# A change to a kernel

A Trainium2 kernel in raw Bass. Each change is traced through the code before it is run; then its result is given, and at the end why.

## The inputs

From the reference program:

~~~python
kernel_name = 'mk_seq_postln_d1_jaxref_r8_49c300'
~~~

The reference program's inputs, by name, type and shape:

~~~text
L0_attn_x: float32 [32, 256, 128]
L0_attn_wq: float32 [128, 128]
L0_attn_wk: float32 [128, 128]
L0_attn_wv: float32 [128, 128]
L0_attn_wo: float32 [128, 128]
L0_attn_bo: float32 [128]
L0_ffn_w1_w: float32 [512, 128]
L0_ffn_w1_s: float32 [512]
L0_ffn_w2_w: float32 [512, 128]
L0_ffn_w2_s: float32 [512]
L0_ffn_h1_w: float32 [512, 512]
L0_ffn_h1_s: float32 [512]
L0_ffn_h2_w: float32 [512, 512]
L0_ffn_h2_s: float32 [512]
L0_ffn_w3_w: float32 [128, 512]
L0_ffn_w3_s: float32 [128]
~~~

## The kernel

This version passes the check below. Parts that the changes do not touch are left out, as marked.

~~~python
from contextlib import ExitStack
import numpy as np
import concourse.bass as bass
from concourse import mybir
F32 = mybir.dt.float32
F32R = mybir.dt.float32r
BF16 = mybir.dt.bfloat16
ACT = mybir.ActivationFunctionType
ALU = mybir.AluOpType
AX_X = mybir.AxisListType.X
AX_XY = mybir.AxisListType.XY
P = 128
BATCH = 32
SEQ = 256
D = 128
HEADS = 16
DH = D // HEADS
BLK = SEQ // P
HALF = HEADS // 2
GROUP = 4
VCOLS = 32
# ... lines 22 to 24 left out
CB = CHUNK // P
CHUNKS = BATCH * SEQ // CHUNK
EPS = 1e-5
# ... lines 28 to 42 stand in the diff
def wait(eng, sem, value):
    if not isinstance(value, int) or value > 0:
        eng.wait_ge(sem, value)
def wait_apart(eng, sem, value, passed):
    wait(eng, sem, value)
# ... lines 48 to 56 stand in the diff
    return b * HEADS + before + 1
def live(index, count):
    return not isinstance(index, int) or 0 <= index < count
def drive(eng, step, first, loop_from, loop_to, last, unroll):
    for t in range(first, loop_from):
# ... lines 62 to 65 left out
    for t in range(loop_to, last + 1):
        step(t, t % 2)
class Carried:
    def __init__(self, nc, ctx):
        def sb(name, shape, dt=F32):
            return ctx.enter_context(nc.sbuf_tensor(name, shape, dt))
        def sem(name):
            return ctx.enter_context(nc.semaphore(name))
        self.id_sb = sb("id_sb", [P, P])
        self.minus_half = sb("minus_half", [P, CB])
        self.x_in = sb("x_in", [P, CB, D])
        self.x_parts = sb("x_parts", [P, 2, CHUNK], F32R)
# ... lines 78 to 82 left out
        self.res = [sb(f"res{i}", [P, BLK, D]) for i in range(2)]
# ... lines 84 to 92 left out
def norm_x1(nc, pool, b, par, carried, passed):
    mv = carried.meanvar[par]
    vareps, rstd = carried.vareps, carried.rstd
    wait_apart(pool, carried.stats_done, (b + 1) * BLK, passed)
    nc.gpsimd.tensor_scalar(vareps[:], mv[:, :, 1], EPS, None, ALU.add).then_inc(carried.eps_done, 1)
    wait(pool, carried.eps_done, b + 2)
    nc.gpsimd.tensor_tensor(rstd[:], vareps[:], carried.minus_half[:, 0:BLK], ALU.pow).then_inc(carried.rstd_done, 1)
    wait(pool, carried.rstd_done, b + 1)
    wait_apart(pool, carried.x1_stored, (b - 1) * DMA, passed)
    for a in range(BLK):
        ins = nc.gpsimd.tensor_scalar(carried.x1_sb[par][:, a, :], carried.res[par][:, a, :], mv[:, a, 0:1],
                                      rstd[:, a:a + 1], ALU.subtract, ALU.mult)
    ins.then_inc(carried.x1_done, 1)
def load_chunk(sp, x1_dram, c, dst, signal):
    for n in range(CHUNK // SEQ):
        sp.dma_start(dst[:, n * BLK:(n + 1) * BLK, :],
                     x1_dram.rearrange("(c n) p a d -> c p n a d", n=CHUNK // SEQ)[c, :, n, :, :]).then_inc(signal, DMA)
def attention(nc, wts, x, xT, wqT, wkT, wvT, woT, bo, qscale, ident, eye, corner, rows, x1_dram, qk_dram, raw_w, scales,
              carried):
    slope = slopes()
    with ExitStack() as ctx:
        def sb(name, shape, dt=F32):
            return ctx.enter_context(nc.sbuf_tensor(name, shape, dt))
        def sem(name):
            return ctx.enter_context(nc.semaphore(name))
# ... lines 118 to 124 stand in the diff
        bo_sb = sb("bo_sb", [P, D])
        qscale_sb = sb("qscale_sb", [P, D])
        eye_f = sb("eye_f", [P, 2, P])
# ... lines 128 to 134 stand in the diff
        xT_sb = [sb(f"xT_sb{i}", [P, SEQ]) for i in range(2)]
# ... lines 136 to 145 stand in the diff
        ones = sb("ones", [P, VCOLS])
        raw = sb("raw", [P, RAW_BUFS, HID])
        ps_a = [ctx.enter_context(nc.psum_tensor(f"ps_a{i}", [P, 512], F32)) for i in range(3)]
        ps_b = [ctx.enter_context(nc.psum_tensor(f"ps_b{i}", [P, 512], F32)) for i in range(2)]
        ps_o = ctx.enter_context(nc.psum_tensor("ps_o", [P, 2, SEQ], F32))
        ps_m = [ctx.enter_context(nc.psum_tensor(f"ps_m{i}", [P, 512], F32)) for i in range(2)]
        passed = {e: sem(f"passed_{e}") for e in ("sp", "dve", "pool")}
        qk_const_landed = sem("qk_const_landed")
        const_landed = sem("const_landed")
        const_set, wq_scaled = sem("const_set"), sem("wq_scaled")
        rows_landed = sem("rows_landed")
# ... lines 157 to 168 stand in the diff
        o_turned, recip_done, normed = sem("o_turned"), sem("recip_done"), sem("normed")
        oT_done, oT_copied = sem("oT_done"), sem("oT_copied")
        wo_done, res_done = sem("wo_done"), sem("res_done")
# ... lines 172 to 176 left out
        for (hi, lo), src in zip(wts, raw_w):
            kt, n = src.shape[1:]
            for a in range(0, kt, HID // n):
                pieces.append(tuple(w[:, a:a + HID // n, :] for w in (hi, lo, src)))
# ... lines 181 to 189 left out
        STEPS = dict(first=-2, loop_from=3, loop_to=BATCH - 3, last=BATCH + 1, unroll=2)
        FIRST = STEPS["first"]
        block = ctx.enter_context(nc.Block())
        @block.sync
        def _(sp):
            sp.dma_start(xT_sb[0][:], xT[0]).then_inc(xT_landed, DMA)
            for dst, src in ((wq_sb, wqT), (qscale_sb, qscale), (wk_sb, wkT)):
                sp.dma_start(dst[:], src).then_inc(qk_const_landed, DMA)
            sp.dma_start(rows_sb, rows).then_inc(rows_landed, DMA)
            for dst, src in ((eye_f, eye), (corner_f, corner), (id_sb, ident), (wv_sb, wvT), (wo_sb, woT), (bo_sb, bo)):
                sp.dma_start(dst[:], src).then_inc(const_landed, DMA)
            sp.wait_ge(xT_landed, DMA)
            sp.dma_start(xT_sb[1][:], xT[1]).then_inc(xT_landed, DMA)
            sp.dma_start(x_sb[0][:], x[0].rearrange("(a p) d -> p a d", p=P)).then_inc(x_landed, DMA)
            def stack(b, par, hf):
# ... lines 205 to 232 stand in the diff
                    max_rows(t, s, 1)
                if live(t - 3, BATCH):
                    wait_apart(sp, x1_done, t - 2, passed["sp"])
# ... lines 236 to 247 stand in the diff
                        sp.wait_ge(rows_laid[s], 2)
                    stack(t + 2, s, 0)
                if live(t + 1, BATCH):
                    max_rows(t + 1, 1 - s, 0)
                if live(t + 1, BATCH) and live(t, BATCH):
                    wait_apart(sp, xb_done, t, passed["sp"])
                    wait_apart(sp, x_landed, (t + 1) * DMA, passed["sp"])
                    sp.dma_start(x_sb[1 - s][:], x[t + 1].rearrange("(a p) d -> p a d", p=P)).then_inc(x_landed, DMA)
                if isinstance(t, int) and t == BATCH - 2:
# ... lines 257 to 260 left out
                if isinstance(t, int) and t == BATCH:
# ... lines 262 to 266 left out
        def _(pe):
# ... lines 268 to 272 left out
            def score_exp(b, par, k, kb):
                h = k ^ 1
                g, j = h % GROUPS, h // GROUPS
                rows_of = slice(g * TILE, g * TILE + KB)
                pe.matmul(ps_b[k % 2][:, kb * SEQ:(kb + 1) * SEQ], k_stack[par][rows_of, j, kb * P:(kb + 1) * P],
                          q_stack[par][rows_of, j, :], start=(kb == 0), stop=False, skip_group_check=True)
            def add_corner(ps, g, turned, sub):
                rows_of = slice(g * TILE, (g + 1) * TILE)
                out = ps[:].rearrange("p (b c) -> p b c", c=P)[:, 0:4:3, sub * TILE:(sub + 1) * TILE]
                return pe.matmul(out, eye_sb[rows_of, sub, :], corner_sb[rows_of, 2 * turned + sub, :, :], start=False,
                                 stop=True, skip_group_check=True)
            def scores(t, s, k):
                in_a, in_b = live(t + 1, BATCH), live(t, BATCH)
                if in_a:
                    if k % HALF == 0:
                        wait(pe, stacked[k // HALF], (t + 2) * GROUPS * DMA)
# ... lines 289 to 295 stand in the diff
                        score_max(t + 1, 1 - s, k, half)
                    if in_b:
                        score_exp(t, s, k, half)
                for sub in range(2):
                    if in_a:
                        mm_a = add_corner(ps_a[A_BANK[k]], k % GROUPS, 0, sub)
                    if in_b:
                        mm_b = add_corner(ps_b[k % 2], (k ^ 1) % GROUPS, 1, sub)
                if in_a:
                    mm_a.then_inc(scores_a, 1)
                if in_b:
                    mm_b.then_inc(scores_b, 1)
# ... lines 308 to 332 stand in the diff
                    pe.wait_ge(const_set, 2)
                if isinstance(t, int) and t == BATCH:
                    pe.wait_ge(carried.xin_landed, CHUNK // SEQ * DMA)
                    pe.wait_ge(max_done, BATCH * HEADS)
                    for a in range(CB):
                        mm = pe.transpose(ps_a[0][:, a * P:(a + 1) * P], carried.x_in[:, a, :], id_sb[:])
# ... lines 339 to 392 stand in the diff
            pe.wait_ge(lo_marked, 1)
            pe.wait_ge(exp_done, BATCH * HEADS)
# ... lines 395 to 415 stand in the diff
                        h = k ^ 1
                        wait(act, scores_b, t * HEADS + k + 1)
                        if k % GROUP == 0:
# ... lines 419 to 449 stand in the diff
                            nc.scalar.activation(pieces[n][0], raw_piece(n), ACT.Copy).then_inc(raw_hi, 1)
                    if isinstance(t, int) and t == FIRST and k == 15:
                        lay_rows(1)
# ... lines 453 to 456 left out
        def _(dve):
            def lay_rows(i):
                nc.vector.tensor_copy(qk_stack[i][:, 0, :, :], rows_sb[:, 0, :].unsqueeze(1).broadcast_to([P, HG, SEQ])
                                      ).then_inc(rows_laid[i], 1)
            def lay_constants():
# ... lines 462 to 479 stand in the diff
                    dve.wait_ge(carried.x_hi, 1)
                    nc.vector.tensor_tensor(carried.x_parts[:, 1, :], ps_a[0][:], carried.x_parts[:, 0, :].bitcast(F32),
                                            ALU.subtract).then_inc(carried.x_lo, 1)
                    dve.wait_ge(lo_seen, N_PIECES)
                    nc.vector.tensor_scalar(has_lo[:], lo_max[:], 0.0, None, ALU.not_equal).then_inc(lo_marked, 1)
                for k in range(HEADS):
                    if live(t + 1, BATCH):
                        if k % HALF == 0:
                            wait(dve, mT_done, (t + 1) * 2 + k // HALF - 1)
                        wait_apart(dve, scores_a, (t + 1) * HEADS + k + 1, passed["dve"])
# ... lines 490 to 498 stand in the diff
                        nc.vector.tensor_tensor(res[s][:].rearrange("p a d -> p (a d)"), ps_m[1][:, 0:BLK * D],
                                                xb_sb[s][:].rearrange("p a d -> p (a d)"), ALU.add).then_inc(res_done, 1)
# ... lines 501 to 518 stand in the diff
                            dve.wait_ge(raw_hi, n + 1)
                            nc.vector.tensor_tensor(lo, raw_piece(n), hi.bitcast(F32), ALU.subtract).then_inc(raw_split, 1)
                        for n in pieces_of(t, k - 3):
# ... lines 522 to 524 left out
                    if isinstance(t, int) and t == FIRST and k == 0:
                        lay_rows(0)
                    if isinstance(t, int) and t == FIRST and k == 7:
                        lay_constants()
                    if isinstance(t, int) and t == FIRST and k == 15:
                        lay_rows(1)
            dve.wait_ge(qk_const_landed, N_QK_CONST * DMA)
            nc.vector.tensor_tensor(wqs_sb[:], wq_sb[:], qscale_sb[:], ALU.mult).then_inc(wq_scaled, 1)
# ... lines 533 to 537 left out
        def _(pool):
            for i in range(2):
                nc.gpsimd.memset(v_aug[i][:, :, :, DH + 1:VCOLS], 0.0).then_inc(v_laid, 1)
                nc.gpsimd.memset(v_aug[i][:, :, :, DH:DH + 1], 1.0).then_inc(v_laid, 1)
# ... lines 542 to 561 stand in the diff
    with ExitStack() as ctx:
        def sb(name, shape, dt=F32):
            return ctx.enter_context(nc.sbuf_tensor(name, shape, dt))
        def sem(name):
            return ctx.enter_context(nc.semaphore(name))
        id_sb, minus_half, sc, sc3, x_in = carried.id_sb, carried.minus_half, carried.sc, carried.sc3, carried.x_in
        xh, xl = (carried.x_parts[:, i, :] for i in range(2))
        xin_landed, xT_done, x_hi, x_lo = carried.xin_landed, carried.xT_done, carried.x_hi, carried.x_lo
        x_res = sb("x_res", [P, CB, D])
# ... lines 571 to 577 left out
        res = sb("res_f", [P, CB, D])
# ... lines 579 to 585 left out
        ps_y = ctx.enter_context(nc.psum_tensor("ps_y", [P, 512], F32))
        ps_x = ctx.enter_context(nc.psum_tensor("ps_x", [P, 512], F32))
        passed = {e: sem(f"passed2_{e}") for e in ("sp", "dve", "pool")}
# ... lines 589 to 594 left out
        res_done, bn_done, stats_done = sem("res2_done"), sem("bn2_done"), sem("stats2_done")
# ... lines 596 to 603 left out
        def _(sp):
            def step(c, s):
                if live(c - 1, CHUNKS):
                    wait_apart(sp, res_done, c - 1, passed["sp"])
                    load_chunk(sp, x1_dram, c - 1, x_res, xres_landed)
                if live(c - 2, CHUNKS):
                    wait_apart(sp, out_done, c - 1, passed["sp"])
                    for n in range(NB):
                        sp.dma_start(out_c[c - 2, :, n, :, :], y_out[:, n * BLK:(n + 1) * BLK, :]).then_inc(out_stored, DMA)
                if live(c + 3, CHUNKS):
                    wait_apart(sp, xT_done, c + 3, passed["sp"])
# ... lines 615 to 626 left out
        def _(pe):
            def product(ps, o, wh, wl, ah, al, kt, ready=None):
                for k in range(kt):
# ... lines 630 to 636 left out
                    mm = pe.matmul(ps[:], w_hi, a_lo, start=False, stop=(k == kt - 1))
                return mm
            def step(c, s, lows):
# ... lines 640 to 644 left out
                if live(c - 1, CHUNKS):
                    wait(pe, res_done, c - 1)
# ... lines 647 to 656 left out
                if live(c + 2, CHUNKS):
                    wait(pe, xin_landed, (c + 3) * NB * DMA)
                    wait(pe, x_lo, c + 2)
                    for a in range(CB):
                        mm = pe.transpose(ps_x[:, a * P:(a + 1) * P], x_in[:, a, :], id_sb[:])
                    mm.then_inc(xT_done, 1)
                if live(c - 1, CHUNKS):
                    wait(pe, y_copied, c)
                    for a in range(CB):
                        mm = pe.transpose(ps_y[:, a * P:(a + 1) * P], y_sb[:, a * P:(a + 1) * P], id_sb[:])
                    mm.then_inc(y_turned, 1)
# ... lines 668 to 683 left out
        def _(act):
# ... lines 685 to 693 left out
            def step(c, s):
                if live(c, CHUNKS):
                    gelus(c, 0, l2_done, g2h, (l3_done, c * KT), (g3_lo, (c - 1) * KT), gelu2_done)
                for o in range(KT):
# ... lines 698 to 702 left out
                    if o == 1 and live(c - 1, CHUNKS):
                        wait(act, l4_done, c)
                        wait(act, y_turned, c - 1)
                        nc.scalar.activation(y_sb[:], ps_y[:], ACT.Copy, scale=sc3[:, 0:1]).then_inc(y_copied, 1)
                if live(c + 2, CHUNKS):
                    wait(act, xT_done, c + 3)
                    wait(act, up_in, (c + 2) * KT)
                    nc.scalar.activation(xh, ps_x[:], ACT.Copy).then_inc(x_hi, 1)
# ... lines 711 to 715 left out
        def _(dve):
            def lows(c, hi, lo, done, signal):
                for o in range(KT):
                    wait(dve, done, c * KT + o + 1)
                    nc.vector.tensor_tensor(lo[:, o, :], gelu_f[:, o, :], hi[:, o, :].bitcast(F32),
                                            ALU.subtract).then_inc(signal, 1)
            def normalise(c):
                wait(dve, rstd_done, c + 1)
                wait(dve, out_stored, c * NB * DMA)
                wait_apart(dve, stats_done, (c + 1) * CB, passed["dve"])
                for a in range(CB):
                    ins = nc.vector.tensor_scalar(y_out[:, a, :], res[:, a, :], meanvar[:, a, 0:1],
                                                  rstd[:, a:a + 1], ALU.subtract, ALU.mult)
                ins.then_inc(out_done, 1)
            def step(c, s):
# ... lines 731 to 734 left out
                if live(c + 1, CHUNKS):
# ... lines 736 to 744 left out
                    for i in range(KT + 1):
# ... lines 746 to 749 left out
                        if i > 0:
                            wait(dve, g1_hi, n)
                            nc.vector.tensor_tensor(g1l[:, i - 1, :], gate_f[:, i - 1, :], g1h[:, i - 1, :].bitcast(F32),
                                                    ALU.subtract).then_inc(g1_lo, 1)
                if live(c + 2, CHUNKS):
                    wait(dve, x_hi, c + 3)
                    nc.vector.tensor_tensor(xl, ps_x[:], xh.bitcast(F32), ALU.subtract).then_inc(x_lo, 1)
                if live(c - 1, CHUNKS):
# ... lines 758 to 760 left out
                    nc.vector.tensor_tensor(res[:].rearrange("p a d -> p (a d)"), ps_y[:],
                                            x_res[:].rearrange("p a d -> p (a d)"), ALU.add).then_inc(res_done, 1)
                if live(c, CHUNKS):
                    lows(c, g3h, g3l, gelu3_done, g3_lo)
                if live(c - 1, CHUNKS):
                    wait(dve, res_done, c)
                    for a in range(CB):
                        nc.vector.bn_stats(bn6[:, a, :], res[:, a, :]).then_inc(bn_done, 1)
                    wait_apart(dve, bn_done, c * CB, passed["dve"])
# ... lines 770 to 773 left out
            normalise(CHUNKS - 1)
        @block.gpsimd
        def _(pool):
            norm_x1(nc, pool, BATCH - 1, (BATCH - 1) % 2, carried, passed["pool"])
            def step(c, s):
                if live(c - 1, CHUNKS):
                    wait(pool, out_done, c - 1)
                    wait_apart(pool, stats_done, c * CB, passed["pool"])
                    nc.gpsimd.tensor_scalar(vareps[:], meanvar[:, :, 1], EPS, None, ALU.add).then_inc(eps_done, 1)
                    wait(pool, eps_done, c)
                    nc.gpsimd.tensor_tensor(rstd[:], vareps[:], minus_half[:], ALU.pow).then_inc(rstd_done, 1)
# ... lines 785 to 791 stand in the diff
            wts.append(tuple(ctx.enter_context(nc.sbuf_tensor(f"{name}_{part}", [P, kt, n], F32R)) for part in ("hi", "lo")))
        scales = [a[n] for n in ("w1_s", "w2_s", "h1_s", "h2_s", "w3_s")]
        carried = Carried(nc, ctx)
        raw_w = [a[n].rearrange("(k p) n -> p k n", p=P) for n in ("w1T", "w2T", "h1T", "h2T", "w3T")]
        attention(nc, wts, a["x"], a["xT"], a["wqT"], a["wkT"], a["wvT"], a["woT"], a["bo"], a["qscale"], a["ident"],
                  a["eye"], a["corner"], a["rows"], x1_dram, qk_dram, raw_w, scales, carried)
        ffn(nc, wts, x1_dram, out, carried)
def bias_rows():
    pos = np.arange(SEQ, dtype=np.float32)
    sub = np.arange(SEQ) // TILE
    first = (sub < 2).astype(np.float32)
    second = 1.0 - first
    sign_first = np.array([-1.0, 1.0, 1.0, 1.0], np.float32)[sub]
    sign_second = np.array([-1.0, -1.0, -1.0, 1.0], np.float32)[sub]
    pairs = [(first * pos, sign_first), (second * pos, sign_second), (-first, sign_first * pos), (-second, sign_second * pos)]
    rows = np.zeros((P, 2, SEQ), np.float32)
    for g in range(GROUPS):
        for r, (query, key) in enumerate(pairs):
            rows[g * TILE + STACK + r, 0], rows[g * TILE + STACK + r, 1] = query, key
        rows[g * TILE + MROW:g * TILE + KB, 1] = 1.0
    return rows
def shape_constants():
    i = np.arange(TILE, dtype=np.float32)
    above = -2.0 * np.maximum(i[None, :] - i[:, None], 0.0)
    corner = np.zeros((GROUPS, TILE, 2, 2, TILE), np.float32)
    corner[:, :, 0, 0], corner[:, :, 0, 1] = above, above.T
    corner[:, :, 1, 0], corner[:, :, 1, 1] = above.T, above
    eye = np.eye(P, dtype=np.float32).reshape(2, TILE, P).transpose(1, 0, 2)
    qscale = np.tile(1.0 / (np.array(slopes()).reshape(HG, GROUPS).T.reshape(-1) * np.sqrt(float(DH))), DH).astype(np.float32)
    return {
        "qscale": np.broadcast_to(qscale, (P, D)),
        "ident": np.eye(P, dtype=np.float32),
        "eye": np.concatenate([eye] * GROUPS, 0),
# ... lines 825 to 830 stand in the diff
    import concourse.bacc as bacc
    from concourse.bass_utils import run_bass_kernel_spmd
# ... lines 833 to 840 stand in the diff
        **shape_constants(),
    }
    nc = bacc.Bacc("TRN2", target_bir_lowering=False, num_devices=1)
    arrays, operands = {}, {}
    for name, value in laid.items():
        value = np.ascontiguousarray(value)
        arrays[f"in_{name}"] = value
        operands[name] = nc.dram_tensor(f"in_{name}", value.shape, mybir.dt.from_np(value.dtype), kind="ExternalInput").ap()
    out = nc.dram_tensor("out_0", (BATCH, SEQ, D), F32, kind="ExternalOutput").ap()
# ... lines 850 to 852 left out
~~~

## The check

Each version is built for the chip and then run in the instruction-level simulator with its race detector on. The run must end, and the outputs must be finite and agree with the reference within bounds. A version can fail by a data race, a semaphore race, a deadlock, NaN or inf, wrong values, a read of memory that it has not written, or a refusal by the build. The simulator fills memory that was never written with NaN and refuses most reads of bytes that still belong to an earlier tile.

## Change 1, to the kernel above

~~~diff
--- before.py
+++ after.py
@@ -28,15 +28,20 @@
 RAW_BUFS = 4
 N_PIECES = 11
 DMA = 16
-STACK = 3 * DH
+PARTS = 3
+TERMS = 6
+STACK = TERMS * DH
 GROUPS = 2
 TILE = P // GROUPS
 HG = HEADS // GROUPS
 HH = HG // 2
-KA = 33
+KA = STACK + 4
 MROW = KA
-KB = KA + 2
-QH, QL, KH, KL = range(4)
+KB = KA + PARTS
+OCOLS = VCOLS // 2
+SLOTS = BLK * HEADS
+SPILLS = (("q", slice(0, 3), (0, 1, 2)), ("q", slice(3, 5), (0, 1)), ("q", slice(5, 6), (0,)),
+          ("k", slice(0, 3), 0), ("k", slice(3, 5), 1), ("k", slice(5, 6), 2))
 def slopes():
     start = 2.0 ** (-2.0 ** (-(np.log2(HEADS) - 3)))
     return [float(np.float32(start * start ** i)) for i in range(HEADS)]
@@ -48,9 +53,10 @@
     if not isinstance(value, int):
         eng.sem_inc(passed, 1)
 PV_AT = (5, 9, 13)
-PE_AT = {"last pv": 1, "turn max 1": 1, "wo": 1, "qk": 5, "turn o 0": 5, "turn max 0": 9, "turn o 1": 9, "v": 13, "turn norm": 13}
-ACT_AT = {"max hi 1": 1, "copy o 1": 2, "qk hi": 6, "max hi 0": 9, "copy o 0": 10, "v": 13, "oT": 14}
-DVE_AT = {"max lo 1": 2, "res": 3, "stats": 4, "qk lo": 6, "norm": (7, 11), "max lo 0": 10}
+LAST_PV = 1
+def packed(h):
+    j, g = divmod(h, GROUP)
+    return j // 2 * HALF + g * 2 + j % 2
 A_BANK = [1 if h == 3 else (h - 4) % HEADS % 3 for h in range(HEADS)]
 def a_released(b, h):
     before = [g for g in range(h - HEADS, h) if A_BANK[g % HEADS] == A_BANK[h]][-1]
@@ -118,7 +124,6 @@
         id_sb, res, meanvar, x1_sb, lo_max, has_lo = (carried.id_sb, carried.res, carried.meanvar, carried.x1_sb,
                                                       carried.lo_max, carried.has_lo)
         rows_sb = carried.x_in.rearrange("p a d -> p (a d)").rearrange("p (n t) -> p n t", n=2)
-        qk_sb = carried.x_parts.rearrange("p n (b t) -> p (n b) t", b=2)
         stats_done, x1_done, x1_stored = carried.stats_done, carried.x1_done, carried.x1_stored
         wq_sb, wk_sb, wv_sb, wo_sb = (sb(n, [P, D]) for n in ("wq_sb", "wk_sb", "wv_sb", "wo_sb"))
         wqs_sb = sb("wqs_sb", [P, D])
@@ -128,7 +133,9 @@
         eye_sb = sb("eye_sb", [P, 2, P], BF16)
         corner_f = sb("corner_f", [P, 4, TILE])
         corner_sb = sb("corner_sb", [P, 4, BLK, TILE], BF16)
-        qk_stack = [sb(f"qk_stack{i}", [P, 2, HG, SEQ], F32R) for i in range(2)]
+        qk_sb = sb("qk_sb", [P, PARTS, 2, SEQ], BF16)
+        qk_rest = sb("qk_rest", [P, 2, SEQ])
+        qk_stack = [sb(f"qk_stack{i}", [P, 2, HG, SEQ], BF16) for i in range(2)]
         q_stack, k_stack = ([tile[:, n, :, :] for tile in qk_stack] for n in range(2))
         probs = sb("probs", [P, HALF, BLK * SEQ])
         v_aug = [sb(f"v_aug{i}", [P, BLK, HEADS, VCOLS]) for i in range(2)]
@@ -136,10 +143,10 @@
         x_sb = [sb(f"x_sb{i}", [P, BLK, D]) for i in range(2)]
         xb_sb = [sb(f"xb_sb{i}", [P, BLK, D]) for i in range(2)]
         negmax = sb("negmax", [P, 2, GROUPS, HH, BLK])
-        mrow_hi = [sb(f"mrow_hi{i}", [BLK * HALF, P], F32R) for i in range(2)]
-        mrow_lo = [sb(f"mrow_lo{i}", [BLK * HALF, P], F32R) for i in range(2)]
-        o_sb = sb("o_sb", [P, HEADS // GROUP, SEQ])
-        recip = sb("recip", [P, BLK, HEADS])
+        mrow = [[sb(f"mrow{i}_{r}", [BLK * HALF, P], BF16) for r in range(PARTS)] for i in range(2)]
+        mrest = [sb(f"mrest{i}", [BLK * HALF, P]) for i in range(2)]
+        o_sb = sb("o_sb", [P, 2, SEQ])
+        recip = sb("recip", [P, SLOTS])
         o_norm = sb("o_norm", [P, BLK, D])
         oT_sb = sb("oT_sb", [P, SEQ])
         bn6 = sb("bn6", [P, BLK, 6])
@@ -157,12 +164,14 @@
         rows_laid = [sem(f"rows_laid{i}") for i in range(2)]
         v_laid = sem("v_laid")
         xT_landed, x_landed = sem("xT_landed"), sem("x_landed")
-        qk_done, qk_hi, qk_lo = sem("qk_done"), sem("qk_hi"), sem("qk_lo")
+        qk_done, qk_first, qk_left = sem("qk_done"), sem("qk_first"), sem("qk_left")
+        qk_second, qk_split = sem("qk_second"), sem("qk_split")
         spilled = sem("spilled")
         stacked = [sem(f"stacked{i}") for i in range(2)]
         v_done, v_copied = sem("v_done"), sem("v_copied")
         scores_a, max_done = sem("scores_a"), sem("max_done")
-        mT_done, m_hi, m_lo = sem("mT_done"), sem("m_hi"), sem("m_lo")
+        mT_done, m_first, m_left = sem("mT_done"), sem("m_first"), sem("m_left")
+        m_second, m_split = sem("m_second"), sem("m_split")
         m_landed = [sem(f"m_landed{i}") for i in range(2)]
         scores_b, exp_done = sem("scores_b"), sem("exp_done")
         pv_done, o_copied = sem("pv_done"), sem("o_copied")
@@ -205,28 +214,32 @@
                 half = slice(hf * HH * SEQ, (hf + 1) * HH * SEQ)
                 src = qk_dram[par].rearrange("n r d (g j) t -> g (r d) n (j t)", g=GROUPS)
                 for g in range(GROUPS):
-                    dst = qk_stack[par][g * TILE:g * TILE + STACK, :, :, :].bitcast(F32).rearrange("p n j t -> p n (j t)")
+                    dst = qk_stack[par][g * TILE:g * TILE + STACK, :, :, :].rearrange("p n j t -> p n (j t)")
                     sp.dma_start(dst[:, :, half], src[g, :, :, half]).then_inc(stacked[hf], DMA)
             def spill(par):
-                src = qk_sb.bitcast(F32)
-                flat = qk_dram[par].rearrange("n r d h t -> (d h) (n r) t")
-                sp.dma_start(flat[:, 1:5, :], src).then_inc(spilled, DMA)
-                sp.dma_start(flat[:, 0:6:5, :], src[:, QH:KL:KH, :]).then_inc(spilled, DMA)
+                for side, slots, part in SPILLS:
+                    n = "qk".index(side)
+                    dst = qk_dram[par, n].rearrange("r d h t -> (d h) r t")[:, slots, :]
+                    if isinstance(part, tuple):
+                        src = qk_sb[:, 0:len(part), n, :]
+                    else:
+                        src = qk_sb[:, part, n, :].unsqueeze(1).broadcast_to([P, slots.stop - slots.start, SEQ])
+                    sp.dma_start(dst, src).then_inc(spilled, DMA)
             def max_rows(b, par, hf):
-                wait_apart(sp, m_lo, b * 2 + hf + 1, passed["sp"])
-                for r, src in enumerate((mrow_hi[hf], mrow_lo[hf])):
+                wait_apart(sp, m_split, b * 2 + hf + 1, passed["sp"])
+                for r in range(PARTS):
                     for g in range(GROUPS):
                         row = g * TILE + MROW + r
                         dst = q_stack[par][row:row + 1, hf * HH:(hf + 1) * HH, :]
-                        sp.dma_start(dst.bitcast(F32).rearrange("p h (b q) -> p (h b) q", b=BLK),
-                                     src[g * HH * BLK:(g + 1) * HH * BLK, :].bitcast(F32)).then_inc(m_landed[hf], DMA)
+                        sp.dma_start(dst.rearrange("p h (b q) -> p (h b) q", b=BLK),
+                                     mrow[hf][r][g * HH * BLK:(g + 1) * HH * BLK, :]).then_inc(m_landed[hf], DMA)
             def step(t, s):
                 if live(t, BATCH) and live(t + 2, BATCH):
                     wait_apart(sp, v_done, t + 1, passed["sp"])
                     wait_apart(sp, xT_landed, (t + 2) * DMA, passed["sp"])
                     sp.dma_start(xT_sb[s][:], xT[t + 2]).then_inc(xT_landed, DMA)
                 if live(t + 1, BATCH):
-                    wait_apart(sp, spilled, (t + 2) * 2 * DMA, passed["sp"])
+                    wait_apart(sp, spilled, (t + 2) * len(SPILLS) * DMA, passed["sp"])
                     wait_apart(sp, scores_b, t * HEADS, passed["sp"])
                     stack(t + 1, 1 - s, 1)
                 if live(t, BATCH):
@@ -236,12 +249,12 @@
                     wait_apart(sp, x1_stored, (t - 3) * DMA, passed["sp"])
                     sp.dma_start(x1_dram[t - 3], x1_sb[1 - s][:]).then_inc(x1_stored, DMA)
                 if live(t + 2, BATCH):
-                    wait_apart(sp, qk_lo, t + 3, passed["sp"])
+                    wait_apart(sp, qk_split, t + 3, passed["sp"])
                     if live(t, BATCH):
                         wait_apart(sp, stacked[0], (t + 1) * GROUPS * DMA, passed["sp"])
                         wait_apart(sp, stacked[1], (t + 1) * GROUPS * DMA, passed["sp"])
                     spill(s)
-                    wait_apart(sp, spilled, (t + 3) * 2 * DMA, passed["sp"])
+                    wait_apart(sp, spilled, (t + 3) * len(SPILLS) * DMA, passed["sp"])
                     if live(t, BATCH):
                         wait_apart(sp, scores_b, t * HEADS + HALF, passed["sp"])
                     if isinstance(t, int) and t < 0:
@@ -289,7 +302,7 @@
                     wait(pe, max_done, a_released(t + 1, k))
                 if in_b:
                     if k % HALF == 0:
-                        wait(pe, m_landed[k // HALF], (t + 1) * 2 * GROUPS * DMA)
+                        wait(pe, m_landed[k // HALF], (t + 1) * PARTS * GROUPS * DMA)
                     wait(pe, exp_done, t * HEADS + k - 1)
                 for half in range(BLK):
                     if in_a:
@@ -308,25 +321,26 @@
             def pv(b, par, j):
                 if j == 0:
                     wait(pe, v_copied, b + 1)
+                    wait(pe, o_copied, b)
                 wait(pe, exp_done, b * HEADS + GROUP * (j + 1))
-                if j % 2 == 0:
-                    wait(pe, o_copied, b * 2 + j // 2)
+                pack, side = divmod(j, 2)
+                v_flat = v_aug[par].rearrange("p b h c -> p b (h c)")
                 for kb in range(BLK):
                     for g in range(GROUP):
                         h = j * GROUP + g
-                        mm = pe.matmul(ps_o[VCOLS * g:VCOLS * (g + 1), j % 2, :],
-                                       v_aug[par][:, kb, h, :], probs[:, h % HALF, kb * SEQ:(kb + 1) * SEQ],
-                                       start=(kb == 0), stop=(kb == BLK - 1), skip_group_check=True)
+                        first = packed(h) * VCOLS - side * OCOLS
+                        mm = pe.matmul(ps_o[VCOLS * g:VCOLS * (g + 1), pack, :],
+                                       v_flat[:, kb, first:first + VCOLS], probs[:, h % HALF, kb * SEQ:(kb + 1) * SEQ],
+                                       start=(side == 0 and kb == 0), stop=(side == 1 and kb == BLK - 1),
+                                       skip_group_check=True)
                 mm.then_inc(pv_done, 1)
-            def turn_max(b, hf):
+            def turn_max(ps, b, hf):
                 wait(pe, max_done, b * HEADS + (hf + 1) * HALF)
-                pe.transpose(ps_m[0][0:BLK * HALF, 0:P], negmax[:, hf, :, :, :].rearrange("p g h a -> p (g h a)"),
+                pe.transpose(ps[0:BLK * HALF, 0:P], negmax[:, hf, :, :, :].rearrange("p g h a -> p (g h a)"),
                              id_sb[:]).then_inc(mT_done, 1)
-            def turn_o(b, qb):
-                wait(pe, o_copied, b * 2 + 2)
-                for j in range(HEADS // GROUP):
-                    mm = pe.transpose(ps_m[1][:, j * P:(j + 1) * P], o_sb[:, j, qb * P:(qb + 1) * P], id_sb[:])
-                mm.then_inc(o_turned, 1)
+            def project(t, s, n, w):
+                return pe.matmul(ps_m[0][:, n * SEQ:(n + 1) * SEQ], w[:], xT_sb[s][:], start=True, stop=True,
+                                 skip_group_check=True)
             def step(t, s):
                 if isinstance(t, int) and t == FIRST + 1:
                     pe.wait_ge(const_landed, N_CONST * DMA)
@@ -339,54 +353,53 @@
                     mm.then_inc(carried.xT_done, 1)
                 for k in range(HEADS):
                     scores(t, s, k)
-                    if k == PE_AT["turn max 1"] and live(t, BATCH):
-                        wait(pe, v_copied, t + 1)
-                        turn_max(t, 1)
-                    if k == PE_AT["wo"] and live(t - 2, BATCH):
+                    if k == 1 and live(t, BATCH):
+                        wait(pe, qk_left, min(t + 2, BATCH) if isinstance(t, int) else t + 2)
+                        turn_max(ps_m[0], t, 1)
+                    if k == 1 and live(t - 2, BATCH):
                         wait(pe, oT_copied, t - 1)
                         for qb in range(BLK):
                             mm = pe.matmul(ps_m[1][:, qb * D:(qb + 1) * D], oT_sb[:, qb * P:(qb + 1) * P], wo_sb[:],
                                            start=True, stop=True)
                         mm.then_inc(wo_done, 1)
-                    if k == PE_AT["qk"] and live(t + 2, BATCH):
+                    if k == 5 and live(t - 1, BATCH):
+                        wait(pe, o_copied, t)
+                        wait(pe, res_done, t - 1)
+                        for qb in range(BLK):
+                            for j in range(2):
+                                mm = pe.transpose(ps_m[1][:, (qb * 2 + j) * P:(qb * 2 + j + 1) * P],
+                                                  o_sb[:, j, qb * P:(qb + 1) * P], id_sb[:])
+                        mm.then_inc(o_turned, 1)
+                    if k == 5 and live(t + 2, BATCH):
                         wait(pe, xT_landed, (t + 3) * DMA)
                         if live(t, BATCH):
-                            wait(pe, m_lo, t * 2 + 2)
+                            wait(pe, m_left, t * 2 + 2)
                         else:
-                            wait(pe, qk_lo, t + 2)
+                            wait(pe, qk_left, t + 2)
                         if isinstance(t, int) and t == FIRST:
                             pe.wait_ge(wq_scaled, 1)
-                        for n, w in enumerate((wqs_sb, wk_sb)):
-                            mm = pe.matmul(ps_m[0][:, n * SEQ:(n + 1) * SEQ], w[:], xT_sb[s][:], start=True, stop=True)
-                        mm.then_inc(qk_done, 1)
-                    if k == PE_AT["turn o 0"] and live(t - 1, BATCH):
-                        if live(t - 2, BATCH):
-                            wait(pe, res_done, t - 1)
-                        turn_o(t - 1, 0)
-                    if k == PE_AT["turn max 0"] and live(t + 1, BATCH):
-                        if live(t + 2, BATCH):
-                            wait(pe, qk_lo, t + 3)
-                        else:
-                            wait(pe, m_lo, t * 2 + 2)
-                        turn_max(t + 1, 0)
-                    if k == PE_AT["turn o 1"] and live(t - 1, BATCH):
-                        wait(pe, normed, (t - 1) * 2 + 1)
-                        turn_o(t - 1, 1)
-                    if k == PE_AT["v"] and live(t + 1, BATCH):
+                        project(t, s, 0, wqs_sb)
+                    if k == 9 and live(t + 1, BATCH):
+                        wait(pe, normed, t)
                         wait(pe, xT_landed, (t + 2) * DMA)
-                        wait(pe, m_lo, (t + 1) * 2 + 1)
                         for tb in range(BLK):
-                            mm = pe.matmul(ps_m[0][:, tb * D:(tb + 1) * D], xT_sb[1 - s][:, tb * P:(tb + 1) * P], wv_sb[:],
-                                           start=True, stop=True)
+                            mm = pe.matmul(ps_m[1][:, SEQ + tb * D:SEQ + (tb + 1) * D], xT_sb[1 - s][:, tb * P:(tb + 1) * P],
+                                           wv_sb[:], start=True, stop=True, skip_group_check=True)
                         mm.then_inc(v_done, 1)
-                    if k == PE_AT["turn norm"] and live(t - 1, BATCH):
-                        wait(pe, normed, (t - 1) * 2 + 2)
+                        turn_max(ps_m[1], t + 1, 0)
+                    if k == 13 and live(t - 1, BATCH):
+                        wait(pe, normed, t)
+                        if live(t + 1, BATCH):
+                            wait(pe, v_copied, t + 2)
+                            wait(pe, m_left, (t + 1) * 2 + 1)
                         for qb in range(BLK):
                             mm = pe.transpose(ps_m[1][:, qb * P:(qb + 1) * P], o_norm[:, qb, :], id_sb[:])
                         mm.then_inc(oT_done, 1)
+                    if k == 13 and live(t + 2, BATCH):
+                        project(t, s, 1, wk_sb).then_inc(qk_done, 1)
                     if k in PV_AT and live(t, BATCH):
                         pv(t, s, PV_AT.index(k))
-                    if k == PE_AT["last pv"] and live(t - 1, BATCH):
+                    if k == LAST_PV and live(t - 1, BATCH):
                         pv(t - 1, 1 - s, 3)
             drive(pe, step, **STEPS)
             pe.wait_ge(ones_set, 1)
@@ -395,21 +408,16 @@
             pe.matmul(ps_b[0][0:VCOLS, 0:N_PIECES], ones[:], has_lo[:], start=True, stop=True).then_inc(lo_counted, 1)
         @block.scalar
         def _(act):
-            def max_hi(b, hf):
+            def max_first(ps, b, hf):
                 wait(act, mT_done, b * 2 + hf + 1)
-                wait(act, m_landed[hf], b * 2 * GROUPS * DMA)
-                nc.scalar.activation(mrow_hi[hf][:], ps_m[0][0:BLK * HALF, 0:P], ACT.Copy).then_inc(m_hi, 1)
-            def copy_o(b, hf):
-                wait(act, pv_done, b * 4 + hf * 2 + 2)
-                wait(act, o_turned, b * 2)
-                nc.scalar.activation(o_sb[:, 2 * hf:2 * hf + 2, :], ps_o[:], ACT.Copy).then_inc(o_copied, 1)
+                wait(act, m_landed[hf], b * PARTS * GROUPS * DMA)
+                nc.scalar.activation(mrow[hf][0][:], ps[0:BLK * HALF, 0:P], ACT.Copy).then_inc(m_first, 1)
             def lay_rows(i):
                 nc.scalar.activation(qk_stack[i][:, 1, :, :], rows_sb[:, 1, :].unsqueeze(1).broadcast_to([P, HG, SEQ]),
                                      ACT.Copy).then_inc(rows_laid[i], 1)
             def step(t, s):
                 if isinstance(t, int) and t == BATCH:
                     act.wait_ge(carried.xT_done, 1)
-                    act.wait_ge(spilled, BATCH * 2 * DMA)
                     nc.scalar.activation(carried.x_parts[:, 0, :], ps_a[0][:], ACT.Copy).then_inc(carried.x_hi, 1)
                 for k in range(HEADS):
                     if live(t, BATCH):
@@ -419,31 +427,29 @@
                             wait(act, pv_done, t * 4 + k // GROUP - 1)
                         nc.scalar.activation(probs[:, h % HALF, :], ps_b[k % 2][:], ACT.Exp,
                                              scale=slope[h]).then_inc(exp_done, 1)
-                    if k == ACT_AT["max hi 1"] and live(t, BATCH):
-                        max_hi(t, 1)
-                    if k == ACT_AT["copy o 1"] and live(t - 1, BATCH):
-                        copy_o(t - 1, 1)
-                    if k == ACT_AT["qk hi"] and live(t + 2, BATCH):
-                        wait(act, qk_done, t + 3)
-                        wait(act, spilled, (t + 2) * 2 * DMA)
-                        nc.scalar.activation(qk_sb[:, QH:KL:KH, :], ps_m[0][:].rearrange("p (n t) -> p n t", n=2),
-                                             ACT.Copy).then_inc(qk_hi, 1)
-                    if k == ACT_AT["max hi 0"] and live(t + 1, BATCH):
-                        max_hi(t + 1, 0)
-                    if k == ACT_AT["copy o 0"] and live(t, BATCH):
-                        copy_o(t, 0)
-                    if k == ACT_AT["v"] and live(t + 1, BATCH):
-                        wait(act, v_done, t + 2)
+                    if k == 1 and live(t, BATCH):
+                        max_first(ps_m[0], t, 1)
+                    if k == 2 and live(t - 1, BATCH):
+                        wait(act, pv_done, t * 4)
+                        wait(act, o_turned, t - 1)
+                        nc.scalar.activation(o_sb[:], ps_o[:], ACT.Copy).then_inc(o_copied, 1)
+                    if k == 9 and live(t + 1, BATCH):
+                        max_first(ps_m[1], t + 1, 0)
                         wait(act, pv_done, t * 4)
                         if isinstance(t, int) and t < 1:
                             act.wait_ge(v_laid, 4)
                         nc.scalar.activation(v_aug[1 - s][:, :, :, 0:DH],
-                                             ps_m[0][:, 0:BLK * D].rearrange("p (a h d) -> p a h d", a=BLK, d=DH),
+                                             ps_m[1][:, SEQ:SEQ + BLK * D].rearrange("p (a h d) -> p a h d", a=BLK, d=DH),
                                              ACT.Copy).then_inc(v_copied, 1)
-                    if k == ACT_AT["oT"] and live(t - 1, BATCH):
+                    if k == 13 and live(t - 1, BATCH):
                         wait(act, oT_done, t)
                         wait(act, wo_done, t - 1)
                         nc.scalar.activation(oT_sb[:], ps_m[1][:, 0:SEQ], ACT.Copy).then_inc(oT_copied, 1)
+                    if k == 13 and live(t + 2, BATCH):
+                        wait(act, qk_done, t + 3)
+                        wait(act, spilled, (t + 2) * len(SPILLS) * DMA)
+                        nc.scalar.activation(qk_sb[:, 0, :, :], ps_m[0][:].rearrange("p (n t) -> p n t", n=2),
+                                             ACT.Copy).then_inc(qk_first, 1)
                     if isinstance(t, int):
                         for n in pieces_of(t, k):
                             act.wait_ge(raw_landed[n % RAW_BUFS], (n // RAW_BUFS + 1) * DMA)
@@ -462,18 +468,19 @@
                 dve.wait_ge(const_landed, N_CONST * DMA)
                 nc.vector.tensor_copy(eye_sb[:], eye_f[:]).then_inc(const_set, 1)
                 nc.vector.tensor_copy(corner_sb[:], corner_f[:].unsqueeze(2).broadcast_to([P, 4, BLK, TILE])).then_inc(const_set, 1)
-            def max_lo(b, hf):
-                wait(dve, m_hi, b * 2 + hf + 1)
-                nc.vector.tensor_tensor(mrow_lo[hf][:], ps_m[0][0:BLK * HALF, 0:P], mrow_hi[hf][:].bitcast(F32),
-                                        ALU.subtract).then_inc(m_lo, 1)
-            def normalise(b, qb):
-                quad = ps_m[1][:].rearrange("p (h c) -> p h c", c=VCOLS)
-                wait(dve, o_turned, b * 2 + qb + 1)
-                nc.vector.reciprocal(recip[:, qb, :], quad[:, :, DH]).then_inc(recip_done, 1)
+            def max_left(ps, b, hf):
+                wait(dve, m_first, b * 2 + hf + 1)
+                wait(dve, m_split, b * 2 + hf - 1)
+                nc.vector.tensor_tensor(mrest[hf][:], ps[0:BLK * HALF, 0:P], mrow[hf][0][:],
+                                        ALU.subtract).then_inc(m_left, 1)
+            def normalise(b):
+                packs = ps_m[1][:].rearrange("p (i c) -> p i c", c=OCOLS)
+                wait(dve, o_turned, b + 1)
+                nc.vector.reciprocal(recip[:], packs[:, :, DH]).then_inc(recip_done, 1)
                 wait(dve, oT_done, b)
-                wait(dve, recip_done, b * 2 + qb + 1)
-                nc.vector.tensor_tensor(o_norm[:, qb, :].rearrange("p (h d) -> p h d", d=DH), quad[:, :, 0:DH],
-                                        recip[:, qb, :].unsqueeze(2).broadcast_to([P, HEADS, DH]),
+                wait(dve, recip_done, b + 1)
+                nc.vector.tensor_tensor(o_norm[:].rearrange("p a (h d) -> p (a h) d", d=DH), packs[:, :, 0:DH],
+                                        recip[:].unsqueeze(2).broadcast_to([P, SLOTS, DH]),
                                         ALU.mult).then_inc(normed, 1)
             def step(t, s):
                 if isinstance(t, int) and t == BATCH:
@@ -490,9 +497,9 @@
                         nc.vector.tensor_reduce(negmax[:, k // HALF, k % GROUPS, k % HALF // GROUPS, :],
                                                 ps_a[A_BANK[k]][:].rearrange("p (b k) -> p b k", b=BLK),
                                                 AX_X, ALU.max, negate=True).then_inc(max_done, 1)
-                    if k == DVE_AT["max lo 1"] and live(t, BATCH):
-                        max_lo(t, 1)
-                    if k == DVE_AT["res"] and live(t - 2, BATCH):
+                    if k == 1 and live(t, BATCH):
+                        max_left(ps_m[0], t, 1)
+                    if k == 1 and live(t - 2, BATCH):
                         wait(dve, wo_done, t - 1)
                         wait(dve, xb_done, t - 1)
                         wait(dve, x1_done, t - 3)
@@ -501,18 +508,20 @@
                         wait(dve, res_done, t - 1)
                         for a in range(BLK):
                             nc.vector.bn_stats(bn6[:, a, :], res[s][:, a, :]).then_inc(bn_done, 1)
-                    if k == DVE_AT["stats"] and live(t - 2, BATCH):
+                    if k == 2 and live(t - 2, BATCH):
                         wait_apart(dve, bn_done, (t - 1) * BLK, passed["dve"])
                         for a in range(BLK):
                             nc.vector.bn_aggr(meanvar[s][:, a, :], bn6[:, a, :]).then_inc(stats_done, 1)
-                    if k == DVE_AT["qk lo"] and live(t + 2, BATCH):
-                        wait(dve, qk_hi, t + 3)
-                        nc.vector.tensor_tensor(qk_sb[:, QL:KL + 1:KH, :], ps_m[0][:].rearrange("p (n t) -> p n t", n=2),
-                                                qk_sb[:, QH:KL:KH, :].bitcast(F32), ALU.subtract).then_inc(qk_lo, 1)
-                    if k in DVE_AT["norm"] and live(t - 1, BATCH):
-                        normalise(t - 1, DVE_AT["norm"].index(k))
-                    if k == DVE_AT["max lo 0"] and live(t + 1, BATCH):
-                        max_lo(t + 1, 0)
+                    if k == 5 and live(t - 1, BATCH):
+                        normalise(t - 1)
+                    if k == 9 and live(t + 1, BATCH):
+                        wait(dve, v_copied, t + 2)
+                        max_left(ps_m[1], t + 1, 0)
+                    if k == 14 and live(t + 2, BATCH):
+                        wait(dve, qk_first, t + 3)
+                        wait(dve, qk_split, t + 2)
+                        nc.vector.tensor_tensor(qk_rest[:], ps_m[0][:].rearrange("p (n t) -> p n t", n=2),
+                                                qk_sb[:, 0, :, :], ALU.subtract).then_inc(qk_left, 1)
                     if isinstance(t, int):
                         for n in pieces_of(t, k - 1):
                             hi, lo, _ = pieces[n]
@@ -542,20 +551,37 @@
             nc.gpsimd.memset(carried.minus_half[:], -0.5).then_inc(carried.eps_done, 1)
             nc.gpsimd.memset(ones[:], 1.0).then_inc(ones_set, 1)
             bo_b = bo_sb[:].unsqueeze(1).broadcast_to([P, BLK, D])
+            def split_max(b, hf):
+                wait(pool, m_left, b * 2 + hf + 1)
+                wait_apart(pool, m_landed[hf], b * PARTS * GROUPS * DMA, passed["pool"])
+                nc.gpsimd.tensor_copy(mrow[hf][1][:], mrest[hf][:]).then_inc(m_second, 1)
+                wait(pool, m_second, b * 2 + hf + 1)
+                nc.gpsimd.tensor_tensor(mrow[hf][2][:], mrest[hf][:], mrow[hf][1][:], ALU.subtract).then_inc(m_split, 1)
             def step(t, s):
                 if isinstance(t, int):
                     for n in pieces_of(t, None):
                         if n >= RAW_BUFS:
                             pool.wait_ge(raw_split, n - RAW_BUFS + 1)
                         nc.gpsimd.dma_start(raw_piece(n), pieces[n][2]).then_inc(raw_landed[n % RAW_BUFS], DMA)
+                if live(t, BATCH):
+                    split_max(t, 1)
+                if live(t - 2, BATCH - 1):
+                    norm_x1(nc, pool, t - 2, s, carried, passed["pool"])
+                if live(t + 1, BATCH):
+                    split_max(t + 1, 0)
                 if live(t - 1, BATCH):
                     if isinstance(t, int) and t == 1:
                         pool.wait_ge(const_landed, N_CONST * DMA)
                     wait(pool, x_landed, t * DMA)
                     wait(pool, res_done, t - 2)
                     nc.gpsimd.tensor_tensor(xb_sb[1 - s][:], x_sb[1 - s][:], bo_b, ALU.add).then_inc(xb_done, 1)
-                if live(t - 2, BATCH - 1):
-                    norm_x1(nc, pool, t - 2, s, carried, passed["pool"])
+                if live(t + 2, BATCH):
+                    wait(pool, qk_left, t + 3)
+                    wait_apart(pool, spilled, (t + 2) * len(SPILLS) * DMA, passed["pool"])
+                    nc.gpsimd.tensor_copy(qk_sb[:, 1, :, :], qk_rest[:]).then_inc(qk_second, 1)
+                    wait(pool, qk_second, t + 3)
+                    nc.gpsimd.tensor_tensor(qk_sb[:, 2, :, :], qk_rest[:], qk_sb[:, 1, :, :],
+                                            ALU.subtract).then_inc(qk_split, 1)
             drive(pool, step, **STEPS)
 def ffn(nc, wts, x1_dram, out, carried):
     (w1h, w1l), (w2h, w2l), (h1h, h1l), (h2h, h2l), (w3h, w3l) = wts
@@ -785,7 +811,7 @@
             drive(pool, step, **STEPS)
 def build(nc, a, out):
     x1_dram = nc.dram_tensor("x1_scratch", [BATCH, P, BLK, D], F32, kind="Internal").ap()
-    qk_dram = nc.dram_tensor("qk_scratch", [2, 2, 3, DH, HEADS, SEQ], F32, kind="Internal").ap()
+    qk_dram = nc.dram_tensor("qk_scratch", [2, 2, TERMS, DH, HEADS, SEQ], BF16, kind="Internal").ap()
     with ExitStack() as ctx:
         wts = []
         for name, kt, n in (("w1", 1, HID), ("w2", 1, HID), ("h1", KT, HID), ("h2", KT, HID), ("w3", KT, D)):
@@ -825,6 +851,9 @@
         "corner": corner.reshape(P, 2, 2, TILE),
         "rows": bias_rows(),
     }
+def by_slot(w):
+    order = sorted(range(HEADS), key=packed)
+    return w.T.reshape(D, HEADS, DH)[:, order].reshape(D, D)
 def by_feature(w):
     return w.reshape(HG, GROUPS, DH, D).transpose(2, 1, 0, 3).reshape(D, D).T
 def kernel(**inputs):
@@ -833,8 +862,8 @@
     x = inputs["L0_attn_x"]
     laid = {
         "x": x, "xT": x.transpose(0, 2, 1),
-        "wqT": by_feature(inputs["L0_attn_wq"]), "wkT": by_feature(inputs["L0_attn_wk"]), "wvT": inputs["L0_attn_wv"].T,
-        "woT": inputs["L0_attn_wo"].T, "bo": np.broadcast_to(inputs["L0_attn_bo"], (P, D)),
+        "wqT": by_feature(inputs["L0_attn_wq"]), "wkT": by_feature(inputs["L0_attn_wk"]), "wvT": by_slot(inputs["L0_attn_wv"]),
+        "woT": by_slot(inputs["L0_attn_wo"].T).T, "bo": np.broadcast_to(inputs["L0_attn_bo"], (P, D)),
         "w1T": inputs["L0_ffn_w1_w"].T, "w2T": inputs["L0_ffn_w2_w"].T, "h1T": inputs["L0_ffn_h1_w"].T,
         "h2T": inputs["L0_ffn_h2_w"].T, "w3T": inputs["L0_ffn_w3_w"].T,
         **{f"{n}_s": inputs[f"L0_ffn_{n}_s"].reshape(-1, P).T for n in ("w1", "w2", "h1", "h2", "w3")},
~~~

### Trace

1. Hunks in order.
- Constants: `STACK`=48, `KA`=`MROW`=52, `KB`=55, `OCOLS`=16, `SLOTS`=32, six `SPILLS`, `packed`.
- Buffers: `qk_sb` becomes its own bf16 tile. `qk_rest`, `mrow[hf][0..2]` and `mrest` are new, `qk_stack` is bf16, `o_sb` is [P,2,256].
- New semaphores: `qk_first/left/second/split`, `m_first/left/second/split`.
- SP: six spill DMAs per batch, six max-row DMAs per half.
- PE: `pv` packs two heads per quadrant. `ps_m[0]` takes max 1 (k=1), q (k=5), k (k=13). `ps_m[1]` takes wo (1), o turn (5), v and max 0 (9), oT (13).
- ACT and DVE: copies and remainders follow that schedule; one `spilled` wait is removed.
- Pool: `split_max`, the qk split, and a new step order.
- Host: bf16 `qk_scratch`, `by_slot`.

2. Do the rows fit, and is the product complete? Rows 0–47 hold terms, 48–51 bias, 52–54 max parts; 55 ≤ `TILE`=64. The q slots are parts 0,1,2,0,1,0 and the k slots 0,0,0,1,1,2, giving q0k0+q1k0+q2k0+q0k1+q1k1+q0k2. The dropped terms are near 2^-24 relative. Positions 0–255 and ±1 are exact in bf16. `lay_rows` writes all 128 partitions first, and key rows `MROW:KB` are 1. `score_max` is left out.

3. Operands. The k spills use a zero-step source; the Trainium skill, "DMA: Bandwidth & Descriptors", allows a repeating source, and each destination slot is named once. No DMA casts, since both sides are bf16. Pool touches only `mrest`, `mrow`, `qk_rest`, `qk_sb`, all SBUF. Each DVE subtract has one PSUM input. SBUF shrinks: the stacks lose 16 KiB per partition, the qk tiles add 5 KiB.

4. Does `pv` accumulate correctly? For h=0, `first`=0: V lands in rows 0–7, the sum in row 8, zeros above. For h=4 (j=1, g=0), `packed`=1 and `first`=16: sixteen memset zeros of slot 0, then V in rows 16–23 and the sum in row 24. The Trainium skill, "PSUM — Partial Sum Buffer", states that a start clears bits, not data, over bank × quadrant. j=0 starts each quadrant, j=1 adds, j=2 starts after pack 0 is finished, j=3 adds. No two groups are open in one quadrant.

5. Slot order. After the turn, the column is (qb·2+pack)·128+32g+16·side, so `i` = qb·16+`packed(h)`. `by_slot` puts head `order[slot]` in column block `slot` of `wvT` and in row block `slot` of `woT`, which matches `v_aug` and `o_norm`.

6. `ps_o` and `o_sb`. ACT copies at k=2 after `pv_done` t·4, reached by `pv(t-1,·,3)` at k=1, and after `o_turned` t−1. `pv(t,s,0)` waits `o_copied` t before writing again. For t=1 the values are 4, 0 and 1.

7. `ps_m[0]`. Can a write meet a reader?
- k=1 waits `qk_left` t+2, which DVE posts at k=14 of step t−1 after `qk_first`.
- k=5 waits `m_left` 2t+2, the subtract for (t,1), which itself followed `m_first`. At t=−1 it waits `qk_left` 1.
- k=13 starts a second group in columns 256–511; q data stays, and ACT reads both after `qk_done`.
- At t=31 the wait is `min(33,32)`=32, posted at t=29. The reader of max (30,1) is covered by `wait(pe, m_left, 63)` at k=13 of t=30.

8. `ps_m[1]`.
- wo waits `oT_copied` t−1; the turn waits `res_done` t−1; k=9 waits `normed` t; k=13 waits `v_copied` t+2 and `m_left` 2t+3.
- The `v_done` wait on ACT is gone. `max_first` waits `mT_done` 2t+3, attached to the transpose issued after the v matmuls; the Trainium skill, "TensorE: Matmul & The Clock Gate", states that matmuls complete in program order.
- ACT and DVE stay off the bank together through `wait(dve, v_copied, t + 2)`.
- At t=−1 and t=0 the k=13 block is skipped. Is the t=0 v write exposed? `scores` at t=0, k=0 waits `m_landed[0]` 96, which follows `m_split` 1, `m_left` 1 and `v_copied` 1. The t=1 turn is covered the same way by `m_landed[0]` 192, behind `m_left` 3 and `v_copied` 2.

9. The split chains. `m_left` and `m_split` count (0,0)=1, (0,1)=2, (1,0)=3. `max_left` waits `m_split` 2b+hf−1, the last reader of the same `mrest[hf]`. ACT and Pool wait `m_landed[hf]` b·96 before overwriting `mrow`. Pool reads its own copy only after `m_second` or `qk_second`. `qk_rest` is rewritten after `qk_split` t+2, and `qk_sb` after `spilled` (t+2)·96.

10. Can partial DMA counts meet a wait? `spilled` waits are multiples of 6·16=96, and the next spill needs `qk_split` t+3, which lies behind both the ACT and Pool waits. `m_landed` waits are multiples of 3·2·16=96, and the next `max_rows` needs `m_split`, behind the same waits. Each total is full when met.

11. Removed `act.wait_ge(spilled, …)`. It guarded `x_parts` while `qk_sb` was a view of it; the view is deleted, so the write at t=32 has no earlier reader. `xT_sb[s]` reloads after `v_done` t+1, posted in step t−1, later than both projections of step t−2.

12. Is there a cycle? Step t=5:
- PE k=1 needs DVE k=14 of step 4.
- Pool `split_max(5,1)` needs DVE k=1; SP then sends rows that PE needs at k=8.
- `norm_x1(3)` needs `stats_done` 8 (DVE k=2) and `x1_stored` 32 (SP step 4).
- `split_max(6,0)` needs DVE k=9 and `m_landed[0]` 576 (SP step 4).
- `xb` needs `x_landed` 80 (SP step 3) and `res_done` 3 (DVE step 4).
- The qk split needs DVE k=14; SP then spills, stacks half 0 and sends max rows, all first needed by PE in step 6.

Every wait points backwards. In steps −2 to 2 and in the tail, any Pool `raw_split` waits precede `split_max(t,1)`; `pieces_of` is left out, so that edge is not traced. At the tail, `qk_split` ends at 32 and `m_split` at 64, equal to the last waits.

13. Weighing. The printed lines show no unordered access, no short count and no layout mismatch. The riskiest new access is the sharing of `ps_m[1]` at k=9 by v and max 0. It is closed by the `mT_done` wait in `max_first`, by `wait(dve, v_copied, t + 2)`, and by the two PE waits at k=13. What stays untraced is `pieces_of` against the new Pool order, and `score_max`. The forecast is a pass.

Verdict before the run: it passes the check (chance of passing: 77 in 100).

### Result

The version passed the check. It also gave the right result on a Trainium2 chip.

## Why change 1 passed

A near version failed with a data race:

~~~text
PsumBankConflict: PSUM bank conflict (core 0): Activation READ(ps_m1) and the earlier PE WRITE(ps_m1) both use PSUM bank 7, partitions 0-31, and nothing orders them: the earlier instruction is PE instruction #46 and engine Activation is only synchronized with PE instructions through #44.
Prior Instruction I-561 :  PE Matmult out=[dt.float32@ps_m1_set+384:[[512, 128], [1, 128]]] in=[dt.float32@wv_sb_set:[[128, 128], [1, 128]], dt.float32@xT_sb0_set+128:[[256, 128], [1, 128]]] start_tensor_calc=True stop_tensor_calc=True tile_size=(128, 128) tile_position=(0, 0)  update:S[v_done]++1
[cut]
~~~

From that version to this one:

~~~diff
--- before.py
+++ after.py
@@ -382,5 +382,4 @@
                     if k == 9 and live(t + 1, BATCH):
                         wait(pe, normed, t)
-                        turn_max(ps_m[1], t + 1, 0)
                         wait(pe, xT_landed, (t + 2) * DMA)
                         for tb in range(BLK):
@@ -388,4 +387,5 @@
                                            wv_sb[:], start=True, stop=True, skip_group_check=True)
                         mm.then_inc(v_done, 1)
+                        turn_max(ps_m[1], t + 1, 0)
                     if k == 13 and live(t - 1, BATCH):
                         wait(pe, normed, t)
@@ -436,5 +436,4 @@
                     if k == 9 and live(t + 1, BATCH):
                         max_first(ps_m[1], t + 1, 0)
-                        wait(act, v_done, t + 2)
                         wait(act, pv_done, t * 4)
                         if isinstance(t, int) and t < 1:
@@ -517,4 +516,5 @@
                         normalise(t - 1)
                     if k == 9 and live(t + 1, BATCH):
+                        wait(dve, v_copied, t + 2)
                         max_left(ps_m[1], t + 1, 0)
                     if k == 14 and live(t + 2, BATCH):
~~~

The weakest place is `ps_m[1]` at `k == 9`. PE writes v into columns 256–511 and the max transpose into columns 0–127 of one bank, and ACT then reads both.

The Trainium skill, "PSUM — Partial Sum Buffer", gives the rule: two engines collide on one bank × quadrant even at disjoint columns, and matmuls complete in program order.

What keeps it right is the position of `turn_max(ps_m[1], t + 1, 0)` after `mm.then_inc(v_done, 1)`. The `mT_done` wait in `max_first` then covers all three PE writes, so `wait(act, v_done, t + 2)` could go.

The near version issued the transpose first. ACT was synchronized through #44, likely that transpose, with two v matmuls still to come. I-561 is the second: offset 384 = `SEQ` + `D`, with `v_done`++. `xT_sb0` means `s` = 1, likely t = −1. The reader is likely the `max_first` copy of partitions 0–15, inside quadrant 0-31, since the v copy there stood behind the `v_done` wait. Message and skill page agree.

`wait(dve, v_copied, t + 2)` keeps the `max_left` read off the bank during ACT's v copy; a version lacking only that line is not run.

The trace in hindsight. Step 8 decided it: it tied the `mT_done` wait to the transpose issued after the v matmuls, the order that the near version lacked. Its counts (96, 192, `m_left` 3, `v_copied` 2) recount correctly, as do those of steps 6, 7, 9, 10 and 12.

Step 3, "Pool touches only `mrest`, `mrow`, `qk_rest`, `qk_sb`", is too wide: the moved `xb` add and `norm_x1` also touch `x_sb`, `xb_sb`, `bo_sb`, `res`, `x1_sb`, `meanvar`, `minus_half`, `vareps` and `rstd`. All are SBUF, so the finding stands.

Step 2 rested on the left-out `score_max`; step 12's untraced edge, from Pool's `raw_split` waits to `split_max(t,1)`, rested on the left-out `pieces_of`. The pass and the right result on the chip settle both doubts for these inputs.

To carry over. When a change puts two PE results into one PSUM bank, check that the wait of the first ACT or DVE reader covers the last PE write into that bank × quadrant that is not itself ordered after that reader, for example through a semaphore attached to that write or to a later PE matmul or transpose, even at disjoint columns, and that the ACT and DVE readers of one bank × quadrant are ordered against each other.
